# A change to a kernel

A Trainium2 kernel in Tile. Each change is traced through the code before it is run; then its result is given, and at the end why.

## The inputs

From the reference program:

~~~python
kernel_name = 'mk_adaln_d1_jaxref_r8_f4a0f6'
~~~

The reference program's inputs, by name, type and shape:

~~~text
L0_attn_x: float32 [2, 1024, 256]
L0_attn_Wq: float32 [256, 2048]
L0_attn_bq: float32 [2048]
L0_attn_Wk: float32 [256, 2048]
L0_attn_bk: float32 [2048]
L0_attn_Wv: float32 [256, 2048]
L0_attn_bv: float32 [2048]
L0_attn_Wo: float32 [2048, 256]
L0_attn_bo: float32 [256]
L0_ffn_wq_gate: int32 [704, 256]
L0_ffn_s_gate: float32 [704]
L0_ffn_wq_up: int32 [704, 256]
L0_ffn_s_up: float32 [704]
L0_ffn_wq_down: int32 [256, 704]
L0_ffn_s_down: float32 [256]
L0_c: float32 [2, 256]
L0_wmod: float32 [256, 1536]
~~~

## The kernel

This version passes the check below.

~~~python
from contextlib import ExitStack
import numpy as np
import concourse.bass as bass
import concourse.tile as tile
from concourse import mybir
from concourse.bass import ts
from concourse.masks import make_identity
from concourse._compat import with_exitstack
F32 = mybir.dt.float32
I32 = mybir.dt.int32
AF = mybir.ActivationFunctionType
ALU = mybir.AluOpType
PSUM = bass.MemoryType.PSUM
P = 128
B, S, D = 2, 1024, 256
H, DH = 16, 128
HID = 704
NT = S // P
KC = D // P
HG = 2
NG = H // HG
NF = (HID + P - 1) // P
QB = 512
NB = S // QB
EPS = 1e-5
ZERO_POINT = 128.0
SCALE = DH ** -0.5
MASKED = -1e37
FLT_MAX = float(np.finfo(np.float32).max)
@with_exitstack
def adaln_block(ctx: ExitStack, tc: tile.TileContext, a, cos_d, sin_d, out):
    nc = tc.nc
    pool = lambda name, bufs, **k: ctx.enter_context(tc.tile_pool(name=name, bufs=bufs, **k))
    const = pool("const", 1)
    small = pool("small", 6)
    xnp = pool("xn", 5)
    fpool = pool("f", 2)
    ps_tr = pool("ps_tr", 2, space=PSUM)
    ps_mm = pool("ps_mm", 2, space=PSUM)
    ps_sc = pool("ps_sc", 2, space=PSUM)
    x = [const.tile([P, NT, D], F32, name=f"x{b}") for b in range(B)]
    x_d = a["L0_attn_x"]
    rows = const.tile([66, P], F32, name="rows")
    nc.gpsimd.memset(rows, 0.0)
    R_BQ, R_BK, R_BV, R_C, R_SD, R_SG, R_SU = 0, 16, 32, 48, 52, 54, 60
    def load_x(b, eng):
        for q in range(4):
            eng.dma_start(
                x[b][:, 2 * q : 2 * q + 2, :],
                x_d[b, 2 * q * P : (2 * q + 2) * P, :].rearrange("(t p) d -> p t d", p=P),
            )
    load_x(0, nc.sync)
    for r, name in ((R_BQ, "L0_attn_bq"), (R_BK, "L0_attn_bk"), (R_BV, "L0_attn_bv")):
        nc.scalar.dma_start(rows[r : r + H, :], a[name].rearrange("(h p) -> h p", p=P))
    nc.scalar.dma_start(rows[R_C : R_C + 4, :], a["L0_c"].rearrange("b (k p) -> (b k) p", p=P))
    nc.scalar.dma_start(rows[R_SD : R_SD + 2, :], a["L0_ffn_s_down"].rearrange("(k p) -> k p", p=P))
    full = (HID // P) * P
    for r, name in ((R_SG, "L0_ffn_s_gate"), (R_SU, "L0_ffn_s_up")):
        nc.scalar.dma_start(rows[r : r + NF - 1, :], a[name][:full].rearrange("(k p) -> k p", p=P))
        nc.scalar.dma_start(
            rows[r + NF - 1 : r + NF, : HID - full],
            a[name][full:].rearrange("(k p) -> k p", k=1),
        )
    ident = const.tile([P, P], F32, name="ident")
    make_identity(nc, ident)
    mask = const.tile([P, NT, P], F32, name="mask")
    nc.gpsimd.memset(mask, 0.0)
    nc.gpsimd.affine_select(
        out=mask[:, NT - 1, :],
        in_=mask[:, NT - 1, :],
        compare_op=ALU.is_ge,
        fill=MASKED,
        base=0,
        pattern=[[-1, P]],
        channel_multiplier=1,
    )
    eps_t = const.tile([P, 1], F32, name="eps_t")
    nc.gpsimd.memset(eps_t, EPS)
    ones = const.tile([P, P], F32, name="ones")
    nc.gpsimd.memset(ones, 1.0)
    cols = const.tile([P, 66], F32, name="cols")
    modT = const.tile([P, 4, KC, B], F32, name="modT")
    gate = {
        (n, b): const.tile([P, D], F32, name=f"g{n}{b}") for n in ("a", "b") for b in range(B)
    }
    bo_bc = const.tile([P, D], F32, name="bo_bc")
    nc.scalar.dma_start(bo_bc, a["L0_attn_bo"].rearrange("(o d) -> o d", o=1).to_broadcast([P, D]))
    bvacc = const.tile([P, D], F32, name="bvacc")
    nc.gpsimd.memset(bvacc, 0.0)
    wmod = fpool.tile([P, KC, 6 * D], F32, tag="f", name="wmod")
    for k in range(KC):
        nc.scalar.dma_start(wmod[:, k, :], a["L0_wmod"][k * P : (k + 1) * P, :])
    pt = ps_tr.tile([P, 512], F32, tag="tr", name="pt_cols")
    nc.tensor.transpose(pt[:, :66], rows, ident[:66, :66])
    nc.vector.tensor_copy(cols, pt[:, :66])
    sc = const.tile([P, B, KC], F32, name="sc")
    nc.scalar.activation(sc.rearrange("p b k -> p (b k)"), cols[:, R_C : R_C + 4], AF.Silu)
    sc_bc = fpool.tile([P, B, KC, P], F32, tag="f", name="sc_bc")
    for b in range(B):
        for k in range(KC):
            nc.vector.tensor_scalar(sc_bc[:, b, k, :], ones, sc[:, b, k : k + 1], None, ALU.mult)
    pm = ps_mm.tile([P, 512], F32, tag="mm", name="pm")
    for n, m in enumerate((0, 1, 3, 4)):
        for f in range(KC):
            at = (n * KC + f) * B
            for k in range(KC):
                nc.tensor.matmul(
                    pm[:, at : at + B],
                    wmod[:, k, m * D + f * P : m * D + (f + 1) * P],
                    sc[:, :, k],
                    start=(k == 0),
                    stop=(k == KC - 1),
                )
    nc.vector.tensor_copy(modT.rearrange("p n f b -> p (n f b)"), pm[:, : 4 * KC * B])
    for n in (1, 3):
        nc.vector.tensor_scalar(modT[:, n], modT[:, n], 1.0, None, ALU.add)
    for n, m in (("a", 2), ("b", 5)):
        for b in range(B):
            pg = ps_mm.tile([P, 512], F32, tag="mm", name=f"pg_{n}{b}")
            for k in range(KC):
                nc.tensor.matmul(
                    pg[:, :D],
                    sc_bc[:, b, k, :],
                    wmod[:, k, m * D : (m + 1) * D],
                    start=(k == 0),
                    stop=(k == KC - 1),
                )
            sgn = xnp.tile([P, D], F32, tag="xn", name=f"sgn_{n}{b}")
            nc.vector.tensor_scalar(sgn, pg[:, :D], 0.0, 2.0, ALU.is_ge, ALU.mult)
            mag = xnp.tile([P, D], F32, tag="xn", name=f"mag_{n}{b}")
            nc.vector.tensor_scalar(mag, pg[:, :D], -1.0, None, ALU.mult)
            nc.vector.scalar_tensor_tensor(mag, pg[:, :D], 0.25, mag, ALU.max, ALU.max)
            nc.vector.scalar_tensor_tensor(gate[n, b], sgn, -1.0, mag, ALU.add, ALU.mult)
    hpool = pool("hT", 1)
    wpool = pool("w", 2)
    vpool = pool("v", 2)
    qkpool = pool("qk", 2)
    rot = pool("rot", 2)
    ppool = pool("p", 4)
    ptpool = pool("pT", 1)
    opool = pool("attnT", 2)
    h2pool = pool("h2", 1)
    spool = pool("s", 2)
    ypool = pool("y", 2)
    cos_t = hpool.tile([P, S], F32, name="cos_t")
    sin_t = hpool.tile([P, S], F32, name="sin_t")
    stats = {}
    def ln_stats(b, name):
        mv = small.tile([P, NT, 2], F32, tag="mv", name=f"mv_{name}{b}", bufs=2)
        for t in range(NT):
            st = small.tile([P, 6], F32, tag="st", name=f"st_{name}{b}_{t}")
            nc.vector.bn_stats(st, x[b][:, t, :])
            nc.vector.bn_aggr(mv[:, t, :], st)
        rstd = small.tile([P, NT], F32, tag="rstd", name=f"rstd_{name}{b}", bufs=2)
        nc.scalar.activation(rstd, mv[:, :, 1], AF.Sqrt, bias=eps_t)
        nc.vector.reciprocal(rstd, rstd)
        stats[b, name] = mv, rstd
    xns = {}
    def ln_scale(b, name, blk):
        mv, rstd = stats[b, name]
        for t in range(4 * blk, 4 * blk + 4):
            xn = xnp.tile([P, D], F32, tag="xn", name=f"xn_{name}{b}_{t}")
            nc.vector.tensor_scalar(
                xn, x[b][:, t, :], mv[:, t, 0:1], rstd[:, t : t + 1], ALU.subtract, ALU.mult
            )
            xns[b, name, t] = xn
    def ln_turn(b, name, blk, which, dest):
        for f in range(KC):
            pt = ps_tr.tile([P, 512], F32, tag="tr", name=f"ptx_{name}{b}_{blk}_{f}")
            for j in range(4):
                nc.tensor.transpose(
                    pt[:, ts(j, P)], xns[b, name, 4 * blk + j][:, ts(f, P)], ident
                )
            nc.vector.tensor_scalar(
                dest[:, f, :],
                pt,
                modT[:, which + 1, f, b : b + 1],
                modT[:, which, f, b : b + 1],
                ALU.mult,
                ALU.add,
            )
    wT = {n: const.tile([P, KC, HID], F32, name=f"w{n}T") for n in ("gate", "up")}
    wdT = [const.tile([P, NF, D], F32, name=f"wdT{b}") for b in range(B)]
    deqs = {}
    def ffn_weight_load(n, r_s):
        raw = fpool.tile([P, NF, D], I32, tag="f", name=f"raw_{n}")
        src = a[f"L0_ffn_wq_{n}"]
        nc.scalar.dma_start(raw[:, : NF - 1, :], src[:full].rearrange("(c p) d -> p c d", p=P))
        nc.scalar.dma_start(raw[: HID - full, NF - 1, :], src[full:])
        deq = fpool.tile([P, NF, D], F32, tag="f", name=f"deq_{n}")
        for c in range(NF):
            m = min(P, HID - c * P)
            nc.gpsimd.tensor_scalar(
                deq[:m, c, :],
                raw[:m, c, :],
                -ZERO_POINT,
                cols[:m, r_s + c : r_s + c + 1],
                ALU.add,
                ALU.mult,
            )
        deqs[n] = deq
    def ffn_weight_turn(n, k):
        for c0, c1 in ((0, 4), (4, NF)):
            pt = ps_tr.tile([P, 512], F32, tag="tr", name=f"ptw_{n}{k}{c0}")
            for c in range(c0, c1):
                m = min(P, HID - c * P)
                nc.tensor.transpose(
                    pt[:, (c - c0) * P : (c - c0) * P + m], deqs[n][:m, c, ts(k, P)], ident[:m, :m]
                )
            w = min(c1 * P, HID) - c0 * P
            nc.scalar.copy(wT[n][:, k, c0 * P : c0 * P + w], pt[:, :w])
    def ffn_down_load():
        raw = fpool.tile([P, KC, HID], I32, tag="f", name="raw_down")
        nc.scalar.dma_start(raw, a["L0_ffn_wq_down"].rearrange("(k p) h -> p k h", p=P))
        deq = fpool.tile([P, KC, NF * P], F32, tag="f", name="deq_down")
        nc.gpsimd.memset(deq[:, :, HID:], 0.0)
        for k in range(KC):
            nc.gpsimd.tensor_scalar(
                deq[:, k, :HID],
                raw[:, k, :],
                -ZERO_POINT,
                cols[:, R_SD + k : R_SD + k + 1],
                ALU.add,
                ALU.mult,
            )
        deqs["down"] = deq
    def ffn_down_turn(c0):
        pt = ps_tr.tile([P, 512], F32, tag="tr", name=f"ptw_down{c0}")
        for c in range(c0, c0 + 2):
            for k in range(KC):
                nc.tensor.transpose(
                    pt[:, (c - c0) * D + k * P : (c - c0) * D + (k + 1) * P],
                    deqs["down"][:, k, ts(c, P)],
                    ident,
                )
        for b in range(B):
            nc.vector.tensor_tensor(
                wdT[b][:, c0 : c0 + 2, :],
                pt.rearrange("p (c d) -> p c d", c=2),
                gate["b", b].unsqueeze(1).to_broadcast([P, 2, D]),
                ALU.mult,
            )
    hT = {}
    def load_proj(b, g):
        w = {}
        for n in ("q", "k", "v"):
            t = wpool.tile([P, KC, HG * DH], F32, tag=f"w{n}", name=f"w{n}_{b}{g}")
            nc.sync.dma_start(
                t, a[f"L0_attn_W{n}"][:, ts(g, HG * DH)].rearrange("(k p) n -> p k n", p=P)
            )
            w[n] = t
        weights[b, g] = w
    def load_out(b, g):
        t = wpool.tile([P, HG, D], F32, tag="wo", name=f"wo_{b}{g}")
        nc.sync.dma_start(
            t, a["L0_attn_Wo"][ts(g, HG * DH), :].rearrange("(h p) d -> p h d", p=P)
        )
        if b == 0:
            for h in range(HG):
                c = R_BV + g * HG + h
                bw = small.tile([P, D], F32, tag="bw", name=f"bw_{g}{h}", bufs=2)
                nc.gpsimd.tensor_scalar(bw, t[:, h, :], cols[:, c : c + 1], None, ALU.mult)
                nc.gpsimd.tensor_tensor(bvacc, bvacc, bw, ALU.add)
        for h in range(HG):
            nc.gpsimd.tensor_tensor(t[:, h, :], t[:, h, :], gate["a", b], ALU.mult)
        weights[b, g]["o"] = t
    gbo = {}
    def bias_row():
        pb = ps_mm.tile([P, 512], F32, tag="mm", name="pbias")
        nc.tensor.matmul(pb[:, :D], ones, bvacc, start=True, stop=True)
        nc.vector.tensor_tensor(bo_bc, pb[:, :D], bo_bc, ALU.add)
        for b in range(B):
            gbo[b] = const.tile([P, D], F32, name=f"gbo{b}")
            nc.gpsimd.tensor_tensor(gbo[b], gate["a", b], bo_bc, ALU.mult)
    def add_bias(b, t):
        nc.gpsimd.tensor_tensor(x[b][:, t, :], x[b][:, t, :], gbo[b], ALU.add)
    vs, qks, outs, dens, rdens, probs, pTs = {}, {}, {}, {}, {}, {}, {}
    weights = {}
    def project_v(b, g, t):
        if t == 0:
            vs[b, g] = vpool.tile([P, NT, HG * DH], F32, tag="v", name=f"v_{b}{g}")
        pv = ps_mm.tile([P, 512], F32, tag="mm", name=f"pv_{b}{g}{t}")
        for j in range(2):
            n, r = divmod(t + j, QB // P)
            for k in range(KC):
                nc.tensor.matmul(
                    pv[:, ts(j, HG * DH)],
                    hT[b, n][:, k, ts(r, P)],
                    weights[b, g]["v"][:, k, :],
                    start=(k == 0),
                    stop=(k == KC - 1),
                )
        nc.scalar.copy(vs[b, g][:, t : t + 2, :].rearrange("p t d -> p (t d)"), pv)
    def project_qk(u, s, n):
        b, g, h = u
        head = g * HG + h
        if n == 0:
            qks[u, s] = qkpool.tile([P, S], F32, tag=f"{s}T", name=f"{s}T_{b}{g}{h}")
        dst = qks[u, s]
        pq = ps_mm.tile([P, 512], F32, tag="mm", name=f"p{s}_{b}{g}{h}{n}")
        for k in range(KC):
            nc.tensor.matmul(
                pq,
                weights[b, g][s][:, k, ts(h, DH)],
                hT[b, n][:, k, :],
                start=(k == 0),
                stop=(k == KC - 1),
            )
        c = (R_BQ if s == "q" else R_BK) + head
        sl, half = ts(n, QB), DH // 2
        r1 = rot.tile([P, QB], F32, tag="r1", name=f"r1_{s}{b}{g}{h}{n}")
        for to, of in ((slice(0, half), slice(half, DH)), (slice(half, DH), slice(0, half))):
            nc.vector.scalar_tensor_tensor(
                r1[to], pq[of], cols[of, c : c + 1], sin_t[of, sl], ALU.add, ALU.mult
            )
        nc.vector.scalar_tensor_tensor(
            dst[:, sl], pq, cols[:, c : c + 1], cos_t[:, sl], ALU.add, ALU.mult
        )
        nc.gpsimd.tensor_tensor(dst[:, sl], dst[:, sl], r1, ALU.add)
    def score(u, i):
        b, g, h = u
        tag = f"{b}{g}{h}{i}"
        qT, kT = qks[u, "q"], qks[u, "k"]
        L = (i + 1) * P
        if i == 0:
            dens[u] = small.tile([P, NT], F32, tag="den", name=f"den_{tag}", bufs=2)
            rdens[u] = small.tile([P, NT], F32, tag="rden", name=f"rden_{tag}", bufs=2)
        ps = ps_sc.tile([P, S], F32, tag="sc", name=f"ps_{tag}")
        for c in range(0, L, 512):
            e = min(L, c + 512)
            nc.tensor.matmul(ps[:, c:e], qT[:, ts(i, P)], kT[:, c:e], start=True, stop=True)
        nmax = small.tile([P, 1], F32, tag="nmax", name=f"nmax_{tag}")
        nc.vector.tensor_tensor_reduce(
            ps[:, :L],
            ps[:, :L],
            mask[:, NT - 1 - i :, :].rearrange("p t k -> p (t k)"),
            -SCALE,
            FLT_MAX,
            ALU.add,
            ALU.min,
            nmax,
        )
        return ps, nmax
    def expo(u, i, ps, nmax):
        b, g, h = u
        tag = f"{b}{g}{h}{i}"
        L = (i + 1) * P
        p = ppool.tile([P, S], F32, tag="p", name=f"p_{tag}")
        nc.scalar.activation(
            p[:, :L], ps[:, :L], AF.Exp, bias=nmax, scale=-1.0, accum_out=dens[u][:, i : i + 1]
        )
        probs[u, i] = p
    def turned(u, i):
        b, g, h = u
        tag = f"{b}{g}{h}{i}"
        blk = i // 4
        if i % 4 == 0:
            pTs[u, blk] = ptpool.tile([P, 4 * (blk + 1), QB], F32, tag=f"pT{blk}", name=f"pT_{tag}")
        p = probs.pop((u, i))
        for c in range(0, i + 1, 4):
            e = min(i + 1, c + 4)
            pt = ps_tr.tile([P, 512], F32, tag="tr", name=f"pt_{tag}_{c}")
            for k in range(c, e):
                nc.tensor.transpose(pt[:, ts(k - c, P)], p[:, ts(k, P)], ident)
            nc.scalar.copy(
                pTs[u, blk][:, c:e, ts(i % 4, P)],
                pt[:, : (e - c) * P].rearrange("p (c q) -> p c q", q=P),
            )
    def values(u, blk):
        b, g, h = u
        if blk == 0:
            outs[u] = opool.tile([P, S], F32, tag="o", name=f"o_{b}{g}{h}")
        po = ps_mm.tile([P, 512], F32, tag="mm", name=f"po_{b}{g}{h}{blk}")
        last = 4 * blk + 3
        for k in range(last + 1):
            off = max(0, k - 4 * blk) * P
            nc.tensor.matmul(
                po[:, off:],
                vs[b, g][:, k, ts(h, DH)],
                pTs[u, blk][:, k, off:],
                start=(k == 0),
                stop=(k == last),
            )
        nc.scalar.copy(outs[u][:, ts(blk, QB)], po)
    def project_out(u, t):
        b, g, h = u
        if t == 0:
            nc.vector.reciprocal(rdens[u], dens[u])
        py = ps_mm.tile([P, 512], F32, tag="mm", name=f"py_{b}{g}{h}{t}")
        nc.tensor.matmul(
            py[:, :D], outs[u][:, ts(t, P)], weights[b, g]["o"][:, h, :], start=True, stop=True
        )
        nc.vector.scalar_tensor_tensor(
            x[b][:, t, :], py[:, :D], rdens[u][:, t : t + 1], x[b][:, t, :], ALU.mult, ALU.add
        )
    h2s, gTs = {}, {}
    def new_h2(b, blk):
        where, tag = (hpool, f"hT{blk}") if b else (h2pool, f"h2{blk}")
        h2s[b, blk] = where.tile([P, KC, QB], F32, tag=tag, name=f"h2_{b}{blk}")
        return h2s[b, blk]
    def hidden(b, blk, c):
        if c == 0:
            gTs[b, blk] = fpool.tile([P, NF, QB], F32, tag="f", name=f"gT_{b}{blk}")
        m = min(P, HID - c * P)
        pg = ps_sc.tile([P, S], F32, tag="sc", name=f"pgu_{b}{blk}{c}")
        for j, n in enumerate(("gate", "up")):
            for k in range(KC):
                nc.tensor.matmul(
                    pg[:m, ts(j, QB)],
                    wT[n][:, k, c * P : c * P + m],
                    h2s[b, blk][:, k, :],
                    start=(k == 0),
                    stop=(k == KC - 1),
                )
        sg = spool.tile([P, QB], F32, tag="sg", name=f"sg_{b}{blk}{c}")
        nc.scalar.activation(sg[:m], pg[:m, :QB], AF.Silu)
        nc.vector.tensor_tensor(gTs[b, blk][:m, c, :], sg[:m], pg[:m, QB:], ALU.mult)
    def down(b, blk, j):
        t = blk * 4 + j
        pd = ps_mm.tile([P, 512], F32, tag="mm", name=f"pd_{b}{t}")
        for c in range(NF):
            m = min(P, HID - c * P)
            nc.tensor.matmul(
                pd[:, :D],
                gTs[b, blk][:m, c, ts(j, P)],
                wdT[b][:m, c, :],
                start=(c == 0),
                stop=(c == NF - 1),
            )
        yo = ypool.tile([P, D], F32, tag="yo", name=f"yo_{b}{t}")
        nc.vector.tensor_tensor(yo, pd[:, :D], x[b][:, t, :], ALU.add)
        nc.sync.dma_start(out[b, ts(t, P), :], yo)
    units = [(b, g, h) for b in range(B) for g in range(NG) for h in range(HG)]
    N = len(units)
    def extras(n, i):
        if n == 3 and i == 2:
            ffn_weight_load("gate", R_SG)
        if n == 4 and i in (1, 5):
            ffn_weight_turn("gate", i // 4)
        if n == 5 and i == 2:
            ffn_weight_load("up", R_SU)
        if n == 6 and i in (1, 5):
            ffn_weight_turn("up", i // 4)
        if n == 7 and i == 2:
            ffn_down_load()
        if n == 8 and i in (1, 3, 5):
            ffn_down_turn(i - 1)
        if n == 13 and i == 6:
            ln_stats(1, "a")
        if n == 14 and i in (4, 6):
            ln_scale(1, "a", i // 2 - 2)
        if n == 14 and i in (5, 7):
            blk = i // 2 - 2
            hT[1, blk] = hpool.tile([P, KC, QB], F32, tag=f"hT{blk}", name=f"hT1_{blk}")
            ln_turn(1, "a", blk, 0, hT[1, blk])
        if n == 14 and i == 2:
            bias_row()
        if n == 15:
            add_bias(0, i)
        if n == 20:
            add_bias(1, i)
        if n == 17 and i == 0:
            ln_stats(0, "b")
        if n == 17 and i in (2, 4):
            ln_scale(0, "b", i // 2 - 1)
        if n == 17 and i in (3, 5):
            blk = i // 2 - 1
            ln_turn(0, "b", blk, 2, new_h2(0, blk))
    with tc.manual_schedule():
        load_proj(0, 0)
        nc.scalar.dma_start(cos_t, cos_d)
        nc.scalar.dma_start(sin_t, sin_d)
        load_out(0, 0)
        load_x(1, nc.sync)
        ln_stats(0, "a")
        for blk in range(NB):
            hT[0, blk] = hpool.tile([P, KC, QB], F32, tag=f"hT{blk}", name=f"hT0_{blk}")
            ln_scale(0, "a", blk)
            ln_turn(0, "a", blk, 0, hT[0, blk])
            for s in ("q", "k"):
                project_qk(units[0], s, blk)
        for t in range(0, NT, 2):
            project_v(0, 0, t)
        for n, u in enumerate(units):
            b, g, h = u
            prev = units[n - 1] if n else None
            nxt = units[n + 1] if n + 1 < N else None
            nb, ng = (b, g + 1) if g + 1 < NG else (b + 1, 0)
            more = nb < B
            if h == 0 and more:
                load_proj(nb, ng)
            for i in range(NT):
                ps, nmax = score(u, i)
                if i >= 2:
                    turned(u, i - 2)
                elif prev:
                    turned(prev, i + 6)
                expo(u, i, ps, nmax)
                extras(n, i)
                if i == 0 and nxt:
                    project_qk(nxt, "q", 0)
                    project_qk(nxt, "k", 0)
                if i == 1 and nxt:
                    project_qk(nxt, "q", 1)
                if i == 2 and prev:
                    values(prev, 1)
                if i == 3 and nxt:
                    project_qk(nxt, "k", 1)
                if i in (3, 4, 5) and prev:
                    for t in ((0, 1), (2, 3, 4), (5, 6, 7))[i - 3]:
                        project_out(prev, t)
                if i == 6:
                    values(u, 0)
                if i == 6 and h == 0 and more:
                    load_out(nb, ng)
                if i in (5, 7) and more:
                    project_v(nb, ng, 4 * h + i - 5)
        u = units[-1]
        turned(u, 6)
        hidden(0, 0, 0)
        turned(u, 7)
        hidden(0, 0, 1)
        values(u, 1)
        hidden(0, 0, 2)
        hidden(0, 0, 3)
        for t in range(NT):
            project_out(u, t)
        hidden(0, 0, 4)
        ln_stats(1, "b")
        ln_scale(1, "b", 0)
        hidden(0, 0, 5)
        for c in range(NF):
            hidden(0, 1, c)
            if c in (1, 2, 3, 4):
                down(0, 0, c - 1)
        ln_turn(1, "b", 0, 2, new_h2(1, 0))
        ln_scale(1, "b", 1)
        for c in range(NF):
            hidden(1, 0, c)
            if c in (1, 2, 3, 4):
                down(0, 1, c - 1)
        ln_turn(1, "b", 1, 2, new_h2(1, 1))
        for c in range(NF):
            hidden(1, 1, c)
            if c in (1, 2, 3, 4):
                down(1, 0, c - 1)
        for j in range(4):
            down(1, 1, j)
_INS = [
    "L0_attn_x", "L0_attn_Wq", "L0_attn_bq", "L0_attn_Wk", "L0_attn_bk", "L0_attn_Wv",
    "L0_attn_bv", "L0_attn_Wo", "L0_attn_bo", "L0_ffn_wq_gate", "L0_ffn_s_gate",
    "L0_ffn_wq_up", "L0_ffn_s_up", "L0_ffn_wq_down", "L0_ffn_s_down", "L0_c", "L0_wmod",
]
def _rotary_tables():
    f = np.float32
    inv = f(1.0) / f(10000.0) ** (np.arange(0, DH, 2, dtype=f) / f(DH))
    pos = np.outer(np.arange(S, dtype=f), inv).T
    cos, sin = np.cos(pos), np.sin(pos)
    return (
        np.ascontiguousarray(np.concatenate([cos, cos]).astype(f)),
        np.ascontiguousarray(np.concatenate([sin, -sin]).astype(f)),
    )
def kernel(**inputs):
    import concourse.bacc as bacc
    from concourse.bass_utils import run_bass_kernel_spmd
    nc = bacc.Bacc(
        "TRN2", target_bir_lowering=False, num_devices=1, dynamic_dma_scratch_size=4096
    )
    arrays, args = {}, {}
    def given(name, v):
        v = np.ascontiguousarray(v)
        arrays[name] = v
        return nc.dram_tensor(name, v.shape, mybir.dt.from_np(v.dtype), kind="ExternalInput").ap()
    for name in _INS:
        args[name] = given(f"in_{name}", inputs[name])
    cos, sin = _rotary_tables()
    cos_d, sin_d = given("rotary_cos", cos), given("rotary_sin", sin)
    out = nc.dram_tensor("out_0", (B, S, D), F32, kind="ExternalOutput").ap()
    with tile.TileContext(nc) as tc:
        adaln_block(tc, args, cos_d, sin_d, out)
    r = run_bass_kernel_spmd(nc, [arrays], core_ids=[0])
    return r.results[0]["out_0"]
~~~

## The check

Each version is built for the chip and then run in the instruction-level simulator with its race detector on. The run must end, and the outputs must be finite and agree with the reference within bounds. A version can fail by a data race, a semaphore race, a deadlock, NaN or inf, wrong values, a read of memory that it has not written, or a refusal by the build. The simulator fills memory that was never written with NaN and refuses most reads of bytes that still belong to an earlier tile. Tile gives a tile its slot at its first write; tiles of one tag take their slots in the order in which the code first writes them, while other ready work may be reordered; a deadlock over slots is found when the kernel is built.

## Change 1, to the kernel above

~~~diff
--- before.py
+++ after.py
@@ -33,10 +33,9 @@
     pool = lambda name, bufs, **k: ctx.enter_context(tc.tile_pool(name=name, bufs=bufs, **k))
     const = pool("const", 1)
     small = pool("small", 6)
-    xnp = pool("xn", 5)
+    xnp = pool("xn", 4)
     fpool = pool("f", 2)
-    ps_tr = pool("ps_tr", 2, space=PSUM)
-    ps_mm = pool("ps_mm", 2, space=PSUM)
+    ps_mm = pool("ps_mm", 4, space=PSUM)
     ps_sc = pool("ps_sc", 2, space=PSUM)
     x = [const.tile([P, NT, D], F32, name=f"x{b}") for b in range(B)]
     x_d = a["L0_attn_x"]
@@ -90,7 +89,7 @@
     wmod = fpool.tile([P, KC, 6 * D], F32, tag="f", name="wmod")
     for k in range(KC):
         nc.scalar.dma_start(wmod[:, k, :], a["L0_wmod"][k * P : (k + 1) * P, :])
-    pt = ps_tr.tile([P, 512], F32, tag="tr", name="pt_cols")
+    pt = ps_mm.tile([P, 512], F32, tag="mm", name="pt_cols")
     nc.tensor.transpose(pt[:, :66], rows, ident[:66, :66])
     nc.vector.tensor_copy(cols, pt[:, :66])
     sc = const.tile([P, B, KC], F32, name="sc")
@@ -136,12 +135,10 @@
     vpool = pool("v", 2)
     qkpool = pool("qk", 2)
     rot = pool("rot", 2)
-    ppool = pool("p", 4)
+    ppool = pool("p", 3)
     ptpool = pool("pT", 1)
     opool = pool("attnT", 2)
     h2pool = pool("h2", 1)
-    spool = pool("s", 2)
-    ypool = pool("y", 2)
     cos_t = hpool.tile([P, S], F32, name="cos_t")
     sin_t = hpool.tile([P, S], F32, name="sin_t")
     stats = {}
@@ -166,7 +163,7 @@
             xns[b, name, t] = xn
     def ln_turn(b, name, blk, which, dest):
         for f in range(KC):
-            pt = ps_tr.tile([P, 512], F32, tag="tr", name=f"ptx_{name}{b}_{blk}_{f}")
+            pt = ps_mm.tile([P, 512], F32, tag="mm", name=f"ptx_{name}{b}_{blk}_{f}")
             for j in range(4):
                 nc.tensor.transpose(
                     pt[:, ts(j, P)], xns[b, name, 4 * blk + j][:, ts(f, P)], ident
@@ -201,7 +198,7 @@
         deqs[n] = deq
     def ffn_weight_turn(n, k):
         for c0, c1 in ((0, 4), (4, NF)):
-            pt = ps_tr.tile([P, 512], F32, tag="tr", name=f"ptw_{n}{k}{c0}")
+            pt = ps_mm.tile([P, 512], F32, tag="mm", name=f"ptw_{n}{k}{c0}")
             for c in range(c0, c1):
                 m = min(P, HID - c * P)
                 nc.tensor.transpose(
@@ -225,7 +222,7 @@
             )
         deqs["down"] = deq
     def ffn_down_turn(c0):
-        pt = ps_tr.tile([P, 512], F32, tag="tr", name=f"ptw_down{c0}")
+        pt = ps_mm.tile([P, 512], F32, tag="mm", name=f"ptw_down{c0}")
         for c in range(c0, c0 + 2):
             for k in range(KC):
                 nc.tensor.transpose(
@@ -350,42 +347,59 @@
             p[:, :L], ps[:, :L], AF.Exp, bias=nmax, scale=-1.0, accum_out=dens[u][:, i : i + 1]
         )
         probs[u, i] = p
+    t32 = [const.tile([P, 4, 2, NT, 32], F32, name=f"t32_{j}") for j in range(2)]
+    for t in t32:
+        nc.gpsimd.memset(t, 0.0)
     def turned(u, i):
         b, g, h = u
-        tag = f"{b}{g}{h}{i}"
-        blk = i // 4
-        if i % 4 == 0:
-            pTs[u, blk] = ptpool.tile([P, 4 * (blk + 1), QB], F32, tag=f"pT{blk}", name=f"pT_{tag}")
+        blk, m, j = i // 4, i // 2, i % 2
+        KT = 4 * (blk + 1)
+        t = t32[m % 2].rearrange("p c j k b -> p (c j k b)")[:, : 4 * 2 * KT * 32]
+        t = t.rearrange("p (c j k b) -> p c j k b", c=4, j=2, k=KT)
         p = probs.pop((u, i))
-        for c in range(0, i + 1, 4):
-            e = min(i + 1, c + 4)
-            pt = ps_tr.tile([P, 512], F32, tag="tr", name=f"pt_{tag}_{c}")
-            for k in range(c, e):
-                nc.tensor.transpose(pt[:, ts(k - c, P)], p[:, ts(k, P)], ident)
-            nc.scalar.copy(
-                pTs[u, blk][:, c:e, ts(i % 4, P)],
-                pt[:, : (e - c) * P].rearrange("p (c q) -> p c q", q=P),
-            )
-    def values(u, blk):
+        nc.vector.transpose(
+            t[:, :, j, : i + 1, :].rearrange("p c k b -> p k c b"),
+            p[:, : (i + 1) * P].rearrange("p (k c a) -> p k c a", c=4, a=32),
+        )
+        if j == 0:
+            return
+        if i % 4 == 1:
+            pTs[u, blk] = ptpool.tile(
+                [P, 4, 4, KT, 32], F32, tag=f"pT{blk}", name=f"pT_{b}{g}{h}{blk}"
+            )
+        at = m % 2 * 2
+        for c in range(4):
+            nc.sync.dma_start(
+                pTs[u, blk][32 * c : 32 * c + 32, :, at : at + 2].rearrange(
+                    "a r j k b -> a r (j k b)"
+                ),
+                t[:, c].rearrange("(r a) j k b -> a r (j k b)", a=32),
+            )
+    pos = {}
+    def values(u, blk, k0, k1):
         b, g, h = u
-        if blk == 0:
+        if blk == 0 and k0 == 0:
             outs[u] = opool.tile([P, S], F32, tag="o", name=f"o_{b}{g}{h}")
-        po = ps_mm.tile([P, 512], F32, tag="mm", name=f"po_{b}{g}{h}{blk}")
+        if k0 == 0:
+            pos[u, blk] = ps_mm.tile([P, 512], F32, tag="mm", name=f"po_{b}{g}{h}{blk}")
+        po = pos[u, blk]
         last = 4 * blk + 3
-        for k in range(last + 1):
-            off = max(0, k - 4 * blk) * P
+        pT = pTs[u, blk].rearrange("p r i k b -> p i r k b")
+        for k in range(k0, k1):
+            off = max(0, k - 4 * blk)
             nc.tensor.matmul(
-                po[:, off:],
+                po[:, off * P :],
                 vs[b, g][:, k, ts(h, DH)],
-                pTs[u, blk][:, k, off:],
+                pT[:, off:, :, k, :],
                 start=(k == 0),
                 stop=(k == last),
             )
-        nc.scalar.copy(outs[u][:, ts(blk, QB)], po)
+        if k1 == last + 1:
+            nc.scalar.copy(outs[u][:, ts(blk, QB)], po)
     def project_out(u, t):
         b, g, h = u
-        if t == 0:
-            nc.vector.reciprocal(rdens[u], dens[u])
+        if t % 4 == 0:
+            nc.vector.reciprocal(rdens[u][:, t : t + 4], dens[u][:, t : t + 4])
         py = ps_mm.tile([P, 512], F32, tag="mm", name=f"py_{b}{g}{h}{t}")
         nc.tensor.matmul(
             py[:, :D], outs[u][:, ts(t, P)], weights[b, g]["o"][:, h, :], start=True, stop=True
@@ -412,7 +426,7 @@
                     start=(k == 0),
                     stop=(k == KC - 1),
                 )
-        sg = spool.tile([P, QB], F32, tag="sg", name=f"sg_{b}{blk}{c}")
+        sg = ppool.tile([P, QB], F32, tag="p", name=f"sg_{b}{blk}{c}")
         nc.scalar.activation(sg[:m], pg[:m, :QB], AF.Silu)
         nc.vector.tensor_tensor(gTs[b, blk][:m, c, :], sg[:m], pg[:m, QB:], ALU.mult)
     def down(b, blk, j):
@@ -427,7 +441,7 @@
                 start=(c == 0),
                 stop=(c == NF - 1),
             )
-        yo = ypool.tile([P, D], F32, tag="yo", name=f"yo_{b}{t}")
+        yo = rot.tile([P, D], F32, tag="r1", name=f"yo_{b}{t}")
         nc.vector.tensor_tensor(yo, pd[:, :D], x[b][:, t, :], ALU.add)
         nc.sync.dma_start(out[b, ts(t, P), :], yo)
     units = [(b, g, h) for b in range(B) for g in range(NG) for h in range(HG)]
@@ -447,8 +461,8 @@
             ffn_down_turn(i - 1)
         if n == 13 and i == 6:
             ln_stats(1, "a")
-        if n == 14 and i in (4, 6):
-            ln_scale(1, "a", i // 2 - 2)
+        if n == 14 and i in (3, 5):
+            ln_scale(1, "a", i // 2 - 1)
         if n == 14 and i in (5, 7):
             blk = i // 2 - 2
             hT[1, blk] = hpool.tile([P, KC, QB], F32, tag=f"hT{blk}", name=f"hT1_{blk}")
@@ -491,39 +505,37 @@
                 load_proj(nb, ng)
             for i in range(NT):
                 ps, nmax = score(u, i)
-                if i >= 2:
-                    turned(u, i - 2)
+                if i >= 1:
+                    turned(u, i - 1)
                 elif prev:
-                    turned(prev, i + 6)
+                    turned(prev, NT - 1)
                 expo(u, i, ps, nmax)
                 extras(n, i)
-                if i == 0 and nxt:
-                    project_qk(nxt, "q", 0)
-                    project_qk(nxt, "k", 0)
-                if i == 1 and nxt:
-                    project_qk(nxt, "q", 1)
-                if i == 2 and prev:
-                    values(prev, 1)
-                if i == 3 and nxt:
-                    project_qk(nxt, "k", 1)
+                if i in (1, 3, 4, 6) and nxt:
+                    project_qk(nxt, *{1: ("q", 0), 3: ("k", 0), 4: ("q", 1), 6: ("k", 1)}[i])
                 if i in (3, 4, 5) and prev:
-                    for t in ((0, 1), (2, 3, 4), (5, 6, 7))[i - 3]:
+                    values(prev, 1, *((0, 2), (2, 4), (4, 8))[i - 3])
+                if i == 7:
+                    values(u, 0, 0, 4)
+                if more and not (b != nb and h == 0):
+                    at = {0: 0, 2: 2, 5: 4, 7: 6}.get(i, NT)
+                    if at < (4 if b == nb else NT):
+                        project_v(nb, ng, at + (4 * h if b == nb else 0))
+                if i == 4 and h == 0 and more:
+                    load_out(nb, ng)
+                if prev:
+                    for t in ((0,), (1,), (2,), (3,), (), (4,), (5,), (6, 7))[i]:
                         project_out(prev, t)
-                if i == 6:
-                    values(u, 0)
-                if i == 6 and h == 0 and more:
-                    load_out(nb, ng)
-                if i in (5, 7) and more:
-                    project_v(nb, ng, 4 * h + i - 5)
         u = units[-1]
-        turned(u, 6)
         hidden(0, 0, 0)
         turned(u, 7)
+        for t in range(4):
+            project_out(u, t)
         hidden(0, 0, 1)
-        values(u, 1)
+        values(u, 1, 0, 8)
         hidden(0, 0, 2)
         hidden(0, 0, 3)
-        for t in range(NT):
+        for t in range(4, NT):
             project_out(u, t)
         hidden(0, 0, 4)
         ln_stats(1, "b")
~~~

### Trace

1. Hunks in order.
- Pools: `xn` goes 5 to 4. `ps_tr` goes, and `ps_mm` grows to 4 under tag `mm`. All `ps_tr` tiles move there.
- `p` goes 4 to 3. `spool` and `ypool` go, `sg` takes tag `p`, and `yo` takes tag `r1`.
- Two const tiles `t32_0`, `t32_1` are added, zeroed on GpSimd.
- `turned` now uses VectorE 32x32 transposes into `t32`, then four SP DMAs into `pTs` of shape `[P, 4, 4, KT, 32]`.
- `values` takes `k0, k1` and keeps `po` open between calls. `project_out` takes reciprocals by halves.
- `extras`: `ln_scale(1, "a", ...)` moves from i = 4, 6 to 3, 5.
- Main loop: `turned` lags by one. `project_qk`, `values(prev, 1)`, `project_v`, `load_out` and `project_out` move. The tail is rearranged.

2. Space. PSUM: `mm` 4 banks plus `sc` 2 x 2 banks gives 8 of 8.
SBUF in bytes per partition: const 70560 (`t32` 16384 included), small 2752, xn 4096, f 24576, hT 16384, w 16384, v 16384, qk 16384, rot 4096, p 12288, pT 24576, attnT 8192, h2 8192. The sum is 224864.
224 KiB less `dynamic_dma_scratch_size=4096` is 225280. It fits by 416 bytes, unless unseen builder constants exceed that.

3. Does the new transpose put each probability in the right place? For unit u, row block i, VectorE gives `t[32r+a, c, j, k, b] = p[32r+b, 128k+32c+a]`. The DMA gives `pT[32c+a, r, at+j, k, b]` that value.
`pT[:, off:, :, k, :]` is read in order i, r, b, so column 128i+32r+b meets key partition 32c+a. For k = 5, blk = 1, off is 1, and blocks i = 5 to 7 were written through k = 5. The algebra holds. Columns k > i are copied but not multiplied; they hold zeros or older finite values because of `nc.gpsimd.memset(t, 0.0)`.

4. Is the DMA source legal? `t[:, c].rearrange("(r a) j k b -> a r (j k b)", a=32)` has dim 0 stepping one partition and dim 1 stepping 32 partitions. The Trainium skill (DMA: Bandwidth & Descriptors) says an SBUF-side pattern with a later dim stepping whole partitions builds and runs, but mis-addresses on the chip because the partition comes from dim 0 only. Whether the simulator models that or walks flat addresses is not in the printed lines. This stays open as a possible wrong read, met only when the program runs.

5. `t32` reuse: m alternates the two tiles. At i = 4 the transpose writes `t32[0]` again after the m = 0 DMA. Tile tracks this WAR, so it is ordered.

6. `po` across calls: opened at i = 3, closed at i = 5, and it holds one `mm` slot. Does that starve the rest? At n = 4, py3, pq and two `ptw` tiles follow before `values(prev, 1, 4, 8)`. From a free pool the other three slots turn over, since their readers on VectorE and ScalarE do not need `po`. No accumulation group shares its bank. Closed for a free pool.

7. `xn` with 4 slots at n = 14: i = 3 writes four tiles of block 0. At i = 5 `ln_scale(1, "a", 1)` stands before `ln_turn(1, "a", 0, ...)`, which is the last reader of those four. VectorE waits for PE transposes that come later in the code. PE reaches them without VectorE's new work, because score(5) needs only expo(3) and the two `pt` tiles find slots. No engine cycle here, though the allocation precedes its release in code order.

8. `wo` with 2 slots: at n = 2, i = 4, `load_out(0, 2)` wants the slot of group 0, still read by `project_out(prev, 4..7)` at i = 5 to 7. SP waits behind it. The DMAs for `pTs[u, 0]` were issued by i = 4, and PE can reach py7. At n = 20 the Pool queue stalls too, so `add_bias(1, 5)` holds the x update of t = 5; py5, po, py6 and py7 then take exactly four `mm` slots. It squeezes through.

9. `vs` with `vpool = pool("v", 2)`: which tiles are live at n = 2, i = 0? `vs[0,0]` was written before the loop, and `vs[0,1]` at n = 0 and 1. Now `at = {0: 0, 2: 2, ...}` with h = 0 calls `project_v(0, 2, 0)`, a third tile whose first write is `nc.scalar.copy(vs[b, g][:, t : t + 2, :]...)`. `vs[0,1]` is needed by units 2 and 3. `vs[0,0]` is still needed by `values(prev, 1, ...)`, where prev = (0, 0, 1), at i = 3, 4 and 5. The old code ran that at i = 2 and `project_v` at i = 5.

10. Follow that wait through the engines. ScalarE order: expo(0), the `vs[0,2]` copy, expo(1), and so on. The copy waits for PE's last `values(prev, 1, 4, 8)` matmul at i = 5.
PE order: score(1) takes the second `sc` slot; score(2) takes the slot expo(0) freed; score(3) needs the slot of score(1), freed only by expo(1). Expo(1) stands behind the copy on ScalarE, a strict FIFO by the Trainium skill (TensorE: Matmul & The Clock Gate). `values(prev, 1, 0, 2)` at i = 3 stands after score(3) on PE.
So copy waits for values, values for score(3), score(3) for expo(1), and expo(1) for the copy. That is a closed cycle inside `tc.manual_schedule()` if code order is kept per engine. A scheduler that lifts expo(1) over the blocked copy would escape. How far that context allows it is not printed.

11. Remaining places. `hT[1,1]` at n = 14, i = 7 follows its last reader, k1 at i = 6. `outs`, `dens` and `pT` have their earlier readers in front. Reciprocals of `[t : t + 4]` follow their `accum_out` writes. The tail's `p(u,7)` is kept while `sg` takes the other two slots.

12. Weighing. The `vs` slot cycle at n = 2 is met at the build and is certain if the written order stands. The partition-stepping DMA of step 4 is second and would show only in the run. If ready work is lifted past the blocked copy, the data mapping of step 3 would let the version pass on flat addressing. The forecast is a deadlock over the `v` slots.

Verdict before the run: it deadlocks (chance of passing: 32 in 100).

### Result

The version deadlocked.

~~~text
DeadlockException: Deadlock detected!
Tile v_02_706 (needed by I-712, InstTensorCopy from kernel.py::290) is waiting for a slot of tag 'v' of pool 'v' (bufs=2); all of that tag's slots are held by v_00_348, v_01_387.
Tile ps_0103_757 (needed by I-758, InstMatmult from kernel.py::328) is waiting for a slot of tag 'sc' of pool 'ps_sc' (bufs=2); all of that tag's slots are held by ps_0101_717, ps_0102_736.
If the tiles on a line above must be live at the same time, raise bufs= for their tag or give some of them another tag.
  line 591, in kernel: with tile.TileContext(nc) as tc:
~~~

## Trying a fix

Steps 9 and 10 found it: `v_02` waits at I-712 while `v_00` and `v_01` hold tag `v`, and `ps_0103` lacks an `sc` slot. The h = 0 calls must follow `values(prev, 1, 4, 8)`; i = 5 and 6 avoid a fifth `mm` tile at n = 20.

~~~diff
--- before.py
+++ after.py
@@ -519,5 +519,5 @@
                     values(u, 0, 0, 4)
                 if more and not (b != nb and h == 0):
-                    at = {0: 0, 2: 2, 5: 4, 7: 6}.get(i, NT)
+                    at = ({0: 0, 2: 2, 5: 4, 7: 6} if h else {5: 0, 6: 2}).get(i, NT)
                     if at < (4 if b == nb else NT):
                         project_v(nb, ng, at + (4 * h if b == nb else 0))
~~~

The third `v` tile is now first written behind the last read of the first, so expo(1) is no longer held. At n = 20, `py5`, `po`, `py6` and `py7` still need all four `mm` slots, with the i = 6 copy ahead of that stall. The partition-stepping DMA source stays untested and could show next. A pass is likelier than not. Chance of passing: 73 in 100.

The patched version was refused by the build.

~~~text
ValueError: I-409: the build refuses the DMA traced at kernel.py:372. Dim 1 of its source access pattern on t32_0_216, [[2048, 32], [65536, 4], [1, 256]] ([step, count] in elements), steps 32 partitions, but only dim 0's step may select partitions of SB. Step partitions in dim 0 only: reorder the other side of the copy instead, or issue one DMA for each step of dim 1.
  line 593, in kernel: r = run_bass_kernel_spmd(nc, [arrays], core_ids=[0])
~~~

### A second try, on top of the first

The first fault is gone: the deadlock no longer shows, and the build now refuses what step 4 left open. I-409 is a DMA reading `t32_0`; its dim 1, [65536, 4], is r: 65536 is 32 rows of 2048 elements, so it steps 32 partitions. The change's `rearrange("(r a) j k b -> a r (j k b)", a=32)` makes it. The count 256 is 2 x 4 x 32, KT being 4. The data needs 32r+a moved to 32c+a, so reordering the other side cannot help: joining r to dim 0 would mix four row groups into 32 destination partitions. One DMA for each pair c, r keeps partitions in dim 0 on both sides. This one call serves both `t32` tiles, both `pTs` shapes and every unit; no other printed DMA splits SBUF partitions.

~~~diff
--- before.py
+++ after.py
@@ -370,10 +370,11 @@
         at = m % 2 * 2
         for c in range(4):
-            nc.sync.dma_start(
-                pTs[u, blk][32 * c : 32 * c + 32, :, at : at + 2].rearrange(
-                    "a r j k b -> a r (j k b)"
-                ),
-                t[:, c].rearrange("(r a) j k b -> a r (j k b)", a=32),
-            )
+            for r in range(4):
+                nc.sync.dma_start(
+                    pTs[u, blk][32 * c : 32 * c + 32, r, at : at + 2].rearrange(
+                        "a j k b -> a (j k b)"
+                    ),
+                    t[32 * r : 32 * r + 32, c].rearrange("a j k b -> a (j k b)"),
+                )
     pos = {}
     def values(u, blk, k0, k1):
~~~

Each DMA now moves 32 partitions of one contiguous run, 256 or 512 elements, to the place that step 3 derives, so dim 0 alone selects partitions. The sixteen DMAs write disjoint bytes and stay in the same place on SP, so the slot order is unchanged. What remains is a later refusal or a wrong value that the two faults hid, in the transposes or the four-dimensional `pT` operand. The mapping checks out, which favours a pass. Chance of passing: 83 in 100.

The patched version passed the check.

The run confirms that both faults are gone and that the values agree; the patched version was not run on a chip. The patch cures both. It gives up the h = 0 projections at i = 0 and 2, now at i = 5 and 6, and turns four `pTs` DMAs per pair of row blocks into sixteen. All `project_v` calls for a new group could instead wait for h = 1. No run tested that, or i = 7 in place of 6. The first try's "must follow" is stricter than the cycle asks: by the code's order, score(5) needs the slot that expo(3) frees, so a `vs` copy that stands behind expo(3) would not close this cycle. No run tested such a place either.

## Why change 1 failed

Two rules decide the case. By the first message, a tile's first write waits until a slot of its tag is released; within the manual schedule the waiting copy also holds what stands behind it on its engine. The link through `expo` is read from the code's order. Before the change, `values(prev, 1)` at i = 2 came ahead of `project_v` at i = 5 and 7.

By the second message, only dim 0 of an SBUF access pattern may select partitions, which is also what the Trainium skill (DMA: Bandwidth & Descriptors) asks. The old `turned` moved keys across partitions on TensorE and copied them with ScalarE, so no DMA had to do it.

On a chip. The build stops while the instructions are being ordered, so no program exists and nothing reaches a chip.

The trace in hindsight. The forecast was right for the first message, and steps 9 and 10 decided it. Step 1 is false in "All `ps_tr` tiles move there": five tile calls used that pool, four move to `mm`, and the one in `turned` is deleted. The SBUF sum recounts to 224864 of 225280. Step 10 left open whether ready work could be lifted past the blocked copy; the message settles that the build found no such way out. Step 4 named the second fault but expected it to show only in the run, and step 12 weighed a pass on flat addressing; the build refuses the pattern outright. Step 3's mapping is borne out by the values of the patched version. Step 8's count at n = 20 also shaped the repair, since a fifth `mm` tile at i = 7 would not have fitted.

To carry over. When a change moves the first write of a multi-buffered tile earlier in a software-pipelined loop, find the last reader of the tile whose slot it takes. Then follow each engine's written order between the two, including other slot waits such as the score banks here. A deadlock can hide a later refusal, so check each new SBUF DMA pattern for a partition step outside dim 0 as well.
